# Moving part of the source-side block counting into the first edge-summing phase, and the rank masks onto the scalar engine

A Trainium2 kernel in raw Bass, reviewed for correctness before it was run.

## The reference

~~~python
import numpy as np
import jax
import jax.numpy as jnp
def _softmax(x, axis=-1):
    return jax.nn.softmax(x, axis=axis)
def _gelu(x):
    return jax.nn.gelu(x, approximate=True)
def _silu(x):
    return jax.nn.silu(x)
def _sigmoid(x):
    return jax.nn.sigmoid(x)
def _layernorm(x, axis=-1, eps=1e-05):
    m = jnp.mean(x, axis=axis, keepdims=True)
    v = jnp.var(x, axis=axis, keepdims=True)
    return (x - m) / jnp.sqrt(v + eps)
def _scatter_add(tgt, idx, src, axis=0):
    return tgt.at[idx].add(src)
def _segment_sum(src, seg, n):
    return jax.ops.segment_sum(src, seg, n)
kernel_name = 'mk_gnn_resnorm_d2_gnn_r8_f81ab7'
def setup_inputs(seed: int=0):
    np.random.seed(seed)
    _w = jnp.asarray
    def _rec_inputs():
        import jax
        import jax.numpy as jnp
        _gk = jax.random.key(seed)
        x = -6.415e-05 + 1 * jax.random.normal(jax.random.fold_in(_gk, 1), (6250, 256), jnp.float32)
        _s = jax.random.randint(jax.random.fold_in(_gk, 2), (50000,), 0, 6250, jnp.int32)
        _d = jax.random.randint(jax.random.fold_in(_gk, 3), (50000,), 0, 6250, jnp.int32)
        _loop = jnp.arange(6250, dtype=jnp.int32)
        src = jnp.concatenate([_s, _d, _loop])
        dst = jnp.concatenate([_d, _s, _loop])
        _o = jnp.argsort(dst, stable=True)
        src = src[_o]
        dst = dst[_o]
        edge_weight = jax.random.uniform(jax.random.fold_in(_gk, 13), (106250,), jnp.float32, 0.0, 0.999998)
        edge_weight_n2 = jax.random.uniform(jax.random.fold_in(_gk, 14), (106250,), jnp.float32, 0.0, 0.999998)
        return (x, src, dst, edge_weight, edge_weight_n2)
    x, src, dst, edge_weight, edge_weight_n2 = _rec_inputs()
    def _L0_gnn_setup():
        import jax, jax.numpy as jnp
        import numpy as np
        EPS = 1e-05
        def layer_norm(x, w, b):
            mu = jnp.mean(x, axis=-1, keepdims=True)
            d = x - mu
            var = jnp.mean(d * d, axis=-1, keepdims=True)
            return d * jax.lax.rsqrt(var + EPS) * w + b
        key = jax.random.key(seed)
        ks = jax.random.split(key, 16)
        N, E, D, B = (5000, 40000, 256, 64)
        s = 1.0 / np.sqrt(D)
        inp = {'node': jax.random.normal(ks[0], (N, D), dtype=jnp.float32), 'edge_index': jax.random.randint(ks[1], (2, E), 0, N, dtype=jnp.int32), 'edge_attr': jax.random.uniform(ks[2], (E,), dtype=jnp.float32), 'batch_ptr': jnp.sort(jax.random.randint(ks[3], (B + 1,), 0, N, dtype=jnp.int32)), 'W_rel': jax.random.normal(ks[4], (D, D), dtype=jnp.float32) * s, 'b_rel': jnp.zeros((D,), dtype=jnp.float32), 'W_root': jax.random.normal(ks[5], (D, D), dtype=jnp.float32) * s, 'ln1_w': jnp.ones((D,), dtype=jnp.float32), 'ln1_b': jnp.zeros((D,), dtype=jnp.float32), 'W1': jax.random.normal(ks[6], (D, D), dtype=jnp.float32) * s, 'b1': jnp.zeros((D,), dtype=jnp.float32), 'ln2_w': jnp.ones((D,), dtype=jnp.float32), 'ln2_b': jnp.zeros((D,), dtype=jnp.float32), 'W2': jax.random.normal(ks[7], (D, D), dtype=jnp.float32) * s, 'b2': jnp.zeros((D,), dtype=jnp.float32)}
        return inp
    _L0_gnn_all = _L0_gnn_setup()
    _L0_gnn_in = {k: v for k, v in _L0_gnn_all.items() if k in ('batch_ptr', 'W_rel', 'b_rel', 'W_root', 'ln1_w', 'ln1_b', 'W1', 'b1', 'ln2_w', 'ln2_b', 'W2', 'b2')}
    del _L0_gnn_all
    def _L1_gnn_setup():
        import jax, jax.numpy as jnp
        import numpy as np
        N_NODES = 12500
        N_EDGES = 100000
        DIM = 256
        EPS = 1e-05
        key = jax.random.key(seed)
        ks = jax.random.split(key, 12)
        H = DIM
        s = 1.0 / np.sqrt(H)
        s2 = 1.0 / np.sqrt(2 * H)
        return {'feat': jax.random.normal(ks[0], (N_NODES, DIM), dtype=jnp.float32), 'src': jax.random.randint(ks[1], (N_EDGES,), 0, N_NODES, dtype=jnp.int32), 'dst': jax.random.randint(ks[2], (N_EDGES,), 0, N_NODES, dtype=jnp.int32), 'iw': jax.random.uniform(ks[3], (N_EDGES,), dtype=jnp.float32), 'ow': jax.random.uniform(ks[4], (N_EDGES,), dtype=jnp.float32), 'gamma': jnp.ones((DIM,), jnp.float32), 'beta': jnp.zeros((DIM,), jnp.float32), 'W_in': jax.random.uniform(ks[5], (H, H), jnp.float32, -s, s), 'b_in': jax.random.uniform(ks[6], (H,), jnp.float32, -s, s), 'W_out': jax.random.uniform(ks[7], (H, H), jnp.float32, -s, s), 'b_out': jax.random.uniform(ks[8], (H,), jnp.float32, -s, s), 'W_x2i': jax.random.uniform(ks[9], (2 * H, 2 * H), jnp.float32, -s2, s2), 'b_x2i': jax.random.uniform(ks[10], (2 * H,), jnp.float32, -s2, s2), 'W_h2h': jax.random.uniform(ks[11], (H, 2 * H), jnp.float32, -s, s)}
    _L1_gnn_all = _L1_gnn_setup()
    _L1_gnn_in = {k: v for k, v in _L1_gnn_all.items() if k in ('gamma', 'beta', 'W_in', 'b_in', 'W_out', 'b_out', 'W_x2i', 'b_x2i', 'W_h2h')}
    del _L1_gnn_all
    return {'x': x, 'src': src, 'dst': dst, 'edge_weight': edge_weight, 'edge_weight_n2': edge_weight_n2, 'L0_gnn_batch_ptr': _L0_gnn_in['batch_ptr'], 'L0_gnn_W_rel': _L0_gnn_in['W_rel'], 'L0_gnn_b_rel': _L0_gnn_in['b_rel'], 'L0_gnn_W_root': _L0_gnn_in['W_root'], 'L0_gnn_ln1_w': _L0_gnn_in['ln1_w'], 'L0_gnn_ln1_b': _L0_gnn_in['ln1_b'], 'L0_gnn_W1': _L0_gnn_in['W1'], 'L0_gnn_b1': _L0_gnn_in['b1'], 'L0_gnn_ln2_w': _L0_gnn_in['ln2_w'], 'L0_gnn_ln2_b': _L0_gnn_in['ln2_b'], 'L0_gnn_W2': _L0_gnn_in['W2'], 'L0_gnn_b2': _L0_gnn_in['b2'], 'L1_gnn_gamma': _L1_gnn_in['gamma'], 'L1_gnn_beta': _L1_gnn_in['beta'], 'L1_gnn_W_in': _L1_gnn_in['W_in'], 'L1_gnn_b_in': _L1_gnn_in['b_in'], 'L1_gnn_W_out': _L1_gnn_in['W_out'], 'L1_gnn_b_out': _L1_gnn_in['b_out'], 'L1_gnn_W_x2i': _L1_gnn_in['W_x2i'], 'L1_gnn_b_x2i': _L1_gnn_in['b_x2i'], 'L1_gnn_W_h2h': _L1_gnn_in['W_h2h']}
def reference(x, src, dst, edge_weight, edge_weight_n2, L0_gnn_batch_ptr, L0_gnn_W_rel, L0_gnn_b_rel, L0_gnn_W_root, L0_gnn_ln1_w, L0_gnn_ln1_b, L0_gnn_W1, L0_gnn_b1, L0_gnn_ln2_w, L0_gnn_ln2_b, L0_gnn_W2, L0_gnn_b2, L1_gnn_gamma, L1_gnn_beta, L1_gnn_W_in, L1_gnn_b_in, L1_gnn_W_out, L1_gnn_b_out, L1_gnn_W_x2i, L1_gnn_b_x2i, L1_gnn_W_h2h):
    import jax
    import jax.numpy as jnp
    def _L0_gnn_ref(node, edge_index, edge_attr, batch_ptr, W_rel, b_rel, W_root, ln1_w, ln1_b, W1, b1, ln2_w, ln2_b, W2, b2):
        import jax, jax.numpy as jnp
        import numpy as np
        EPS = 1e-05
        def layer_norm(x, w, b):
            mu = jnp.mean(x, axis=-1, keepdims=True)
            d = x - mu
            var = jnp.mean(d * d, axis=-1, keepdims=True)
            return d * jax.lax.rsqrt(var + EPS) * w + b
        N = node.shape[0]
        src, dst = (edge_index[0], edge_index[1])
        msg = node[src] * edge_attr[:, None]
        agg = jax.ops.segment_sum(msg, dst, num_segments=N)
        cnt = jax.ops.segment_sum(jnp.ones_like(edge_attr), dst, num_segments=N)
        agg = agg / jnp.maximum(cnt, 1.0)[:, None]
        h = agg @ W_rel.T + b_rel + node @ W_root.T
        h = jax.nn.relu(layer_norm(h @ W1.T + b1, ln1_w, ln1_b))
        h = jax.nn.relu(layer_norm(h @ W2.T + b2, ln2_w, ln2_b))
        return h
    def _L1_gnn_ref(feat, src, dst, iw, ow, gamma, beta, W_in, b_in, W_out, b_out, W_x2i, b_x2i, W_h2h):
        import jax, jax.numpy as jnp
        import numpy as np
        N_NODES = 12500
        N_EDGES = 100000
        DIM = 256
        EPS = 1e-05
        N = feat.shape[0]
        num_steps = 1
        mean = jnp.mean(feat, axis=0)
        var = jnp.var(feat, axis=0)
        h = (feat - mean) * jax.lax.rsqrt(var + EPS) * gamma + beta
        for _ in range(num_steps):
            feat_in = h @ W_in + b_in
            feat_out = h @ W_out + b_out
            a_in = jax.ops.segment_sum(feat_in[src] * iw[:, None], dst, num_segments=N)
            a_out = jax.ops.segment_sum(feat_out[dst] * ow[:, None], src, num_segments=N)
            a = jnp.concatenate((a_in, a_out), axis=1)
            xi = a @ W_x2i + b_x2i
            hh = h @ W_h2h
            i_i, i_n = jnp.split(xi, 2, axis=1)
            h_i, h_n = jnp.split(hh, 2, axis=1)
            input_gate = jax.nn.sigmoid(i_i + h_i)
            new_gate = jnp.tanh(i_n + h_n)
            h = new_gate + input_gate * (h - new_gate)
        return h
    edge_index = jnp.stack([src, dst])
    x = _layernorm(x + _L0_gnn_ref(x, edge_index, edge_weight, L0_gnn_batch_ptr, L0_gnn_W_rel, L0_gnn_b_rel, L0_gnn_W_root, L0_gnn_ln1_w, L0_gnn_ln1_b, L0_gnn_W1, L0_gnn_b1, L0_gnn_ln2_w, L0_gnn_ln2_b, L0_gnn_W2, L0_gnn_b2), axis=-1)
    x = _layernorm(x + _L1_gnn_ref(x, src, dst, edge_weight, edge_weight_n2, L1_gnn_gamma, L1_gnn_beta, L1_gnn_W_in, L1_gnn_b_in, L1_gnn_W_out, L1_gnn_b_out, L1_gnn_W_x2i, L1_gnn_b_x2i, L1_gnn_W_h2h), axis=-1)
    return x
_drawn_inputs = setup_inputs
def setup_inputs(seed=0):
    import zlib
    import numpy as np
    out = dict(_drawn_inputs(seed))
    spreads = {'L0_gnn_b_rel': (0.0, 0.1),
     'L0_gnn_ln1_w': (1.0, 0.2),
     'L0_gnn_ln1_b': (0.0, 0.1),
     'L0_gnn_b1': (0.0, 0.1),
     'L0_gnn_ln2_w': (1.0, 0.2),
     'L0_gnn_ln2_b': (0.0, 0.1),
     'L0_gnn_b2': (0.0, 0.1),
     'L1_gnn_gamma': (1.0, 0.2),
     'L1_gnn_beta': (0.0, 0.1)}
    factors = {'L1_gnn_b_x2i': 7.408}
    for name, (base, spread) in spreads.items():
        noise = np.random.default_rng([zlib.crc32(name.encode()), seed]).standard_normal(out[name].shape)
        drawn = base * np.exp(spread * noise) if base else spread * noise
        out[name] = jnp.asarray(drawn.astype(out[name].dtype))
    for name, factor in factors.items():
        out[name] = (out[name] * factor).astype(out[name].dtype)
    return out
~~~

## The kernel before

This version passed the check below.

Parts that the change does not touch are left out, as marked.

~~~python
import concourse.bass as bass
from concourse import mybir
from contextlib import ExitStack
F32 = mybir.dt.float32
I32 = mybir.dt.int32
BF16 = mybir.dt.bfloat16
ALU = mybir.AluOpType
ACT = mybir.ActivationFunctionType
AX = mybir.AxisListType
ENG = mybir.EngineType
N = 6250
E = 106250
D = 256
P = 128
EPS = 1e-5
NB = -(-N // P)
NP = NB * P
LAST = N - (NB - 1) * P
UN = 8
NC = -(-E // (P * 2 * UN)) * 2 * UN
NS = -(-(NC + NB - 1) // (2 * UN)) * 2 * UN
IT = NS // (2 * UN)
TJ = -(-(NS + 12) // P)
TW = TJ * P
F = 3
AW = D + 2
KT = D // P
RING = 4
HOTS = 8
LAG = 6
AHEAD = 12
SG = 4
NR = NS + 16
BW = 56
assert BW >= IT >= NB
def build(nc, a, out):
    ctx = ExitStack()
    with ctx:
        def sb(name, shape, dt=F32):
            return ctx.enter_context(nc.sbuf_tensor(name, shape, dt))
        sems = []
        def sem(name):
            s = ctx.enter_context(nc.semaphore(name))
            sems.append(s)
            return s
        y_dram = nc.dram_tensor("y_nodes", (NP, D), F32, kind="Internal").ap()
        part_dram = nc.dram_tensor("gate_parts", (NP, 2 * D), F32, kind="Internal").ap()
        list_dram = {k: nc.dram_tensor(f"{k}_list", (P * NS, F), I32, kind="Internal").ap() for k in ("dst", "src")}
# ... lines 49 to 142 left out
        ps = [ctx.enter_context(nc.psum_tensor(f"ps{k}", [P, 512], F32)) for k in range(8)]
# ... lines 144 to 175 left out
        C_MSG, C_MM, C_ADD = 2 * UN, RING, RING
# ... lines 177 to 211 left out
        def tile_loads_r(sp, t, h):
            sp.wait_ge(d["o_stats"], t - 1)
            sp.dma_start(xs[:, h, :], a["x"][bass.ds(t * P, P), :]).then_inc(d[f"xs_loaded{h}"], 16)
            sp.dma_start(xT[:, h, :].rearrange("p (t n) -> p t n", t=KT),
                         a["xT"][:, :, bass.ds(t * P, P)]).then_inc(d[f"xs_loaded{h}"], 16)
        def y_store(sp, t, h):
            sp.wait_ge(d["y_ready"], t + 1)
            sp.dma_start(y_dram[bass.ds(t * P, P), :], yo[:, h, :]).then_inc(d[f"y_stored{h}"], 16)
        def p_load(sp, t):
            sp.dma_start(p_y, y_dram[bass.ds(t * P, P), :]).then_inc(d["p_y_loaded"], 16)
        def p_store(sp, t):
            sp.wait_ge(d["p_out_ready"], t + 2)
            sp.dma_start(part_dram[bass.ds(t * P, P), :], p_out).then_inc(d["p_out_stored"], 16)
            sp.wait_ge(d["p_out_stored"], 16 * t + 16)
            sp.sem_inc(d["p_out_free"], 1)
        def f_load(sp, t, q):
            sp.dma_start(yt[:, q, :], y_dram[bass.ds(t * P, P), :]).then_inc(d[f"f_loaded{q}"], 16)
            sp.dma_start(part[:, q, :], part_dram[bass.ds(t * P, P), :]).then_inc(d[f"f_loaded{q}"], 16)
        def out_store(sp, t, h):
            sp.wait_ge(d["f_out"], t + 1)
            sp.dma_start(out[bass.ds(t * P, P), :], fo[:, h, :]).then_inc(d[f"out_stored{h}"], 16)
        @block.sync
        def _(sp):
# ... lines 235 to 252 left out
            y_store(sp, NB - 1, 0)
            sp.wait_ge(s_exp, 2 * IT)
            reload_list(sp, "src")
            sp.wait_ge(d["y_stored0"], 16 * ((NB + 1) // 2))
# ... lines 257 to 281 left out
        def scatter_pool(pool, k):
# ... lines 283 to 285 left out
            def body(i):
                for h in range(2):
                    c = 2 * UN * i + UN * h
                    ge_(pool, s_sct[k][h], 16 * UN * i)
                    nc.gpsimd.tensor_copy(sc_s[:, h, :, :], src[:, bass.ds(c, UN), :]).then_inc(s_stg[k], 1)
                    nc.gpsimd.tensor_copy(pos_s[:, h, :], pos_i[:, bass.ds(c, UN)]).then_inc(s_stg[k], 1)
                    wait_apart(pool, s_stg[k], 4 * i + 2 * h + 2)
                    for j in range(UN):
                        nc.gpsimd.indirect_dma_start(
                            out=list_dram[k], out_offset=bass.IndirectOffsetOnAxis(ap=pos_s[:, h, j:j + 1], axis=0),
                            in_=sc_s[:, h, j, :], in_offset=None).then_inc(s_sct[k][h], 16)
            body(0)
            with pool.Fori(1, NC // (2 * UN)) as i:
# ... lines 299 to 313 left out
        def _(pool):
# ... lines 315 to 340 left out
            uns = pool.value_load(flag_i[0:1, 0:1], min_val=0, max_val=1)
            with pool.If(uns > 0):
                scatter_pool(pool, "dst")
            gather_pool(pool, a["x"], 0)
# ... lines 345 to 349 left out
            gather_pool(pool, y_dram, 2)
            def h_tile(t, q):
                pool.wait_ge(d[f"f_loaded{q}"], 8 * (t - q) + 32)
                nc.gpsimd.tensor_tensor(hh[:, q, :], yt[:, q, :], st_row[:, 0, :], ALU.mult).then_inc(s_hm, 1)
                pool.wait_ge(s_hm, t + 1)
                nc.gpsimd.tensor_tensor(hh[:, q, :], hh[:, q, :], st_row[:, 1, :], ALU.add).then_inc(d["h_ready"], 1)
            def rstd(t, h):
                pool.wait_ge(d["f_stats"], t + 3)
                nc.gpsimd.tensor_tensor(rsd[:, 4 + h:5 + h], mv[:, h, 1:2], epsc[:, :], ALU.add).then_inc(s_ve, 1)
                pool.wait_ge(s_ve, t + 1)
                nc.gpsimd.tensor_tensor(rsd[:, 6 + h:7 + h], rsd[:, 4 + h:5 + h], mhalf[:, :], ALU.pow).then_inc(d["f_rstd"], 1)
            pool.wait_ge(d["bn_rows_copied"], 1)
            h_tile(0, 0)
            h_tile(1, 1)
            def four(i):
                for u in range(4):
                    t = 4 * i + u
                    if not isinstance(t, int) or t + 2 < NB:
                        h_tile(t + 2, (u + 2) % 4)
                    rstd(t, u % 2)
            with pool.Fori(0, (NB - 1) // 4 - 1) as i:
                four(i)
            four((NB - 1) // 4 - 1)
            rstd(NB - 1, 0)
        def scale_act(act, phase, first=0, end=IT, extra=None):
            with act.Fori(first, end) as i:
                for s in range(2 * UN):
                    t = 2 * UN * i + s
                    act.wait_ge(s_gat[s], 16 * (IT * phase) + 16 * i + 16)
                    act.wait_ge(s_mm, phase * NS + t + 1)
                    nc.scalar.activation(msg[:, s % RING, 0:D + 1], g_row[:, s, :], ACT.Copy,
                                         scale=rec_s[:, s // UN, s % UN, 2:3].bitcast(F32)).then_inc(s_msg, 1)
                    if extra is not None:
                        extra(i, s)
        @block.scalar
        def _(act):
            raw_loads = [
                (wrel, a["W_rel"].rearrange("(t p) n -> p t n", p=P)),
                (wroot, a["W_root"].rearrange("(t p) n -> p t n", p=P)),
                (w1T, a["W1T"].rearrange("(t p) n -> p t n", p=P)),
                (w2T[:, :, :], a["W2T"].rearrange("(t p) n -> p t n", p=P)),
                (winT, a["W_inT"].rearrange("(t p) n -> p t n", p=P)),
                (woutT, a["W_outT"].rearrange("(t p) n -> p t n", p=P)),
                (wx, a["W_x2i"].rearrange("(t p) n -> p t n", p=P)),
                (wh[:, :, :], a["W_h2h"].rearrange("(t p) n -> p t n", p=P)),
                (brl[:, :], a["b_rel"]), (bio[:, 0, :], a["b_in"]), (bio[:, 1, :], a["b_out"]),
                (gb[:, 0, :], a["gamma"]), (gb[:, 1, :], a["beta"]), (bx[0:1, :], a["b_x2i"]),
                (b1r, a["b1"])]
            for k, n in enumerate(("ln1_w", "ln1_b", "ln2_w", "ln2_b", "b2")):
                raw_loads.append((rows[:, k, :], a[n].broadcast_to((P, D))))
            for t, v in raw_loads:
                act.dma_start(t, v).then_inc(s_wt, 16)
            def signs(first, end):
                with act.Fori(first, end) as b:
                    nc.scalar.activation(sign_o, blk["src"], ACT.Sign, bias=half_b[:, bass.ds(b, 1)],
                                         accum_out=sgn[:, bass.ds(b, 1)]).then_inc(s_sgn, 1)
                    act.wait_ge(s_sgn, b + 1)
            act.wait_ge(s_blk, 1)
            signs(0, 9)
            act.wait_ge(s_cst, 1)
            act.wait_ge(s_one, 1)
            act.wait_ge(s_wt, 16 * 20)
            nc.scalar.copy(sel3[:, 0, :, 0], bio[:, 0, :])
            nc.scalar.copy(sel3[:, 1, :, 1], bio[:, 1, :])
            for k in range(KT):
                ins = nc.scalar.activation(brb[:, k, :], ones[:, :], ACT.Copy, scale=brl[:, k:k + 1])
            ins.then_inc(s_fwc, 1)
            fused = [wP[:, :, :].rearrange("p t n -> p (t n)"), wQ[:, :, :].rearrange("p t n -> p (t n)"), cb[:, :],
                     b1w[:, 0, :], b1w[:, 1, :], b2w[:, 0, :], b2w[:, 1, :], r3[:, :]]
            for n, o in enumerate(fused):
                act.wait_ge(s_fw, n + 1)
                nc.scalar.copy(o, ps[4 + n % 2][0:o.shape[0], 0:o.shape[1]]).then_inc(s_fwc, 1)
            signs(9, NB)
            scale_act(act, 0)
            def a_tile(t, h):
                act.wait_ge(d["rc_ready"], t + 1)
                act.wait_ge(d["agg_transposed"], t + 1)
                nc.scalar.activation(aggS[:, h, :], acc_a[:, bass.ds(t * AW, D)], ACT.Copy,
                                     scale=rsd[:, h:h + 1]).then_inc(d["agg_scaled"], 1)
                act.wait_ge(d["agg_transposed"], t + 3)
                act.wait_ge(d["z1_ready"], t + 1)
                nc.scalar.copy(aggT[:, h, :], ps[0][:, 0:D]).then_inc(d["aggT_copied"], 1)
                act.wait_ge(d["z1_stats"], t + 1)
                nc.scalar.activation(rsd[:, 2 + h:3 + h], mv[:, h, 1:2], ACT.Sqrt, bias=epsc[:, 0:1]).then_inc(d["z1_std"], 1)
            def b_tile(t, h):
                act.wait_ge(d["z1_norm"], t + 1)
                nc.scalar.activation(u1[:, h, :], u1[:, h, :], ACT.Relu).then_inc(d["r1_relu"], 1)
                act.wait_ge(d["r1_transposed"], t + 1)
                act.wait_ge(d["z2_ready"], t + 1)
                nc.scalar.copy(rT[:, h, :], ps[2][:, 0:D]).then_inc(d["rT_copied"], 1)
                act.wait_ge(d["z2_stats"], t + 1)
                nc.scalar.activation(rsd[:, 4 + h:5 + h], mv[:, 2 + h, 1:2], ACT.Sqrt, bias=epsc[:, 0:1]).then_inc(d["z2_std"], 1)
                act.wait_ge(d["o_stats"], t + 1)
                nc.scalar.activation(rsd[:, 6 + h:7 + h], mv[:, 4 + h, 1:2], ACT.Sqrt, bias=epsc[:, 0:1]).then_inc(d["o_std"], 1)
            a_tile(0, 0)
            def pair(i):
                for h in (1, 0):
                    a_tile(2 * i + (2 - h), h)
# ... lines 448 to 450 left out
            act.wait_ge(d["bn_stats_ready"], 1)
            nc.scalar.activation(rsd[:, 8:8 + KT], fst[:, :, 1], ACT.Sqrt, bias=epsc[:, 0:1]).then_inc(d["bn_std"], 1)
            act.wait_ge(s_gdt, 1)
            scale_act(act, 1)
            def p_act(t, s):
                if s == 1:
                    act.wait_ge(s_rec, NS + AHEAD + NS // SG + 3)
                    act.wait_ge(s_add, C_ADD + 2 * NS)
                    act.wait_ge(d["p_transposed"], t + 1)
                    nc.scalar.copy(p_s1, acc_a[:, bass.ds(t * AW, D)]).then_inc(d["p_s1_staged"], 1)
                if s == 6:
                    act.wait_ge(d["p_transposed"], t + 2)
                    act.wait_ge(d["p_product"], t + 1)
                    nc.scalar.copy(p_yT, ps[4][:, 0:D])
                    nc.scalar.copy(p_s1T, ps[4][:, D:2 * D]).then_inc(d["p_copied"], 1)
                if s == 15:
                    act.wait_ge(d["p_product"], t + 2)
                    act.wait_ge(d["p_out_free"], t + 1)
                    nc.scalar.copy(p_out, ps[5][:, :]).then_inc(d["p_out_ready"], 1)
            scale_act(act, 2, 0, NB, p_act)
            scale_act(act, 2, NB, IT)
            def s_tile(t, h):
                ge_(act, d["f_transposed"], t - 1)
                nc.scalar.copy(s2S[:, h, :], acc_b[:, bass.ds(t * AW, D)]).then_inc(d["s2_staged"], 1)
            def c_tile(t, h):
                act.wait_ge(d["f_transposed"], t + 1)
# ... lines 477 to 498 left out
            g_tile(NB - 1, 0)
        def steps_pe(pe, phase, first=0, end=IT, extra=None):
            with pe.Fori(first, end) as i:
                for s in range(2 * UN):
# ... lines 503 to 506 left out
                    nc.tensor.matmul(ps[s % RING][:, 0:AW], oneh[:, s % HOTS, :], msg[:, s % RING, :],
                                     start=True, stop=True).then_inc(s_mm, 1)
                    if extra is not None:
                        extra(i, s)
        @block.tensor
        def _(pe):
            pe.wait_ge(s_cst, 1)
            def totals(n):
                pe.wait_ge(s_cnt, n + 1)
                nc.tensor.matmul(ps[6][:, 0:BW], ones[:, :], cnt[:, :], start=True, stop=True)
                nc.tensor.matmul(ps[6][:, 64:64 + BW], ltri[:, :], cnt[:, :], start=True, stop=True).then_inc(s_tot, 1)
                if n == 0:
                    pe.wait_ge(s_flt, 1)
                    nc.tensor.matmul(ps[6][:, 128:129], ones[:, :], bad[:, :], start=True, stop=True).then_inc(s_tot, 1)
                pe.wait_ge(s_tr, n + 1)
                for j in range(TJ):
                    last = nc.tensor.matmul(ps[6 + j // 4][:, j % 4 * P:(j % 4 + 1) * P],
                                            stp[:, TJ + j:TJ + j + 1].broadcast_to((P, P)), ident[:, :], start=True, stop=True)
                for j in range(TJ if n == 0 else 0):
                    last = nc.tensor.matmul(ps[2 + j // 4][0:1, j % 4 * P:(j % 4 + 1) * P], stp[:, j:j + 1], ident[:, :],
                                            start=True, stop=True)
                last.then_inc(s_trd, 1)
            pe.wait_ge(s_wt, 16 * 20)
            pe.wait_ge(s_fwc, 1)
            for q, lhs in enumerate((wrel, wroot)):
                for m in range(KT):
                    for k in range(KT):
                        last = nc.tensor.matmul(ps[4 + q][:, m * D:(m + 1) * D], lhs[:, k, m * P:(m + 1) * P], w1T[:, k, :],
                                                start=(k == 0), stop=(k == KT - 1))
                last.then_inc(s_fw, 1)
            pe.wait_ge(s_fwc, 2)
            for k in range(KT):
                nc.tensor.matmul(ps[4][:, 0:D], brb[:, k, :], w1T[:, k, :], start=(k == 0), stop=False)
            nc.tensor.matmul(ps[4][:, 0:D], ones[0:1, :], b1r, start=False, stop=True).then_inc(s_fw, 1)
            for n in range(2 * KT):
                q, m = n // KT, n % KT
                pe.wait_ge(s_fwc, 3 + n)
                for k in range(KT):
                    last = nc.tensor.matmul(ps[4 + (n + 1) % 2][:, :], (winT, woutT)[q][:, k, m * P:(m + 1) * P], wx[:, q * KT + k, :],
                                            start=(k == 0), stop=(k == KT - 1))
                last.then_inc(s_fw, 1)
            pe.wait_ge(s_fwc, 3 + 2 * KT)
            for q in range(2):
                for k in range(KT):
                    nc.tensor.matmul(ps[4 + (2 * KT + 1) % 2][0:3, :], sel3[:, q, k, :], wx[:, q * KT + k, :], start=(q == 0 and k == 0), stop=False)
            nc.tensor.matmul(ps[4 + (2 * KT + 1) % 2][0:3, :], one3[0:1, :], bx[0:1, :], start=False, stop=True).then_inc(s_fw, 1)
            totals(0)
            steps_pe(pe, 0, 0, 1)
            totals(1)
            steps_pe(pe, 0, 1, IT)
            def a_tile(t, h):
                pe.wait_ge(d["agg_scaled"], t + 1)
                pe.wait_ge(d["aggT_copied"], t + 1)
                for k in range(KT):
                    last = nc.tensor.transpose(ps[0][:, k * P:(k + 1) * P], aggS[:, h, k * P:(k + 1) * P], ident[:, :])
                last.then_inc(d["agg_transposed"], 1)
                pe.wait_ge(d[f"xs_loaded{h}"], 16 * t + (16 if h else 32))
                pe.wait_ge(d["aggT_copied"], t + 2)
                pe.wait_ge(d["z1_stats"], t)
                for k in range(KT):
                    nc.tensor.matmul(ps[1][:, 0:D], xT[:, h, k * P:(k + 1) * P], wQ[:, k, :], start=(k == 0), stop=False)
                for k in range(KT):
                    last = nc.tensor.matmul(ps[1][:, 0:D], aggT[:, h, k * P:(k + 1) * P], wP[:, k, :], start=False, stop=(k == KT - 1))
                last.then_inc(d["z1_ready"], 1)
            def b_tile(t, h):
                pe.wait_ge(d["r1_relu"], t + 1)
                pe.wait_ge(d["rT_copied"], t)
                for k in range(KT):
                    last = nc.tensor.transpose(ps[2][:, k * P:(k + 1) * P], u1[:, h, k * P:(k + 1) * P], ident[:, :])
                last.then_inc(d["r1_transposed"], 1)
                pe.wait_ge(d["rT_copied"], t + 1)
                pe.wait_ge(d["z2_stats"], t)
                for k in range(KT):
                    last = nc.tensor.matmul(ps[3][:, 0:D], rT[:, h, k * P:(k + 1) * P], w2T[:, k, :], start=(k == 0), stop=(k == KT - 1))
# ... lines 581 to 594 left out
            for q in range(2):
                for k in range(KT):
                    last = nc.tensor.matmul(ps[5][:, q * D + k * P:q * D + (k + 1) * P], spread[q][:, k, :], ident[:, :],
                                            start=True, stop=True)
            n = 0
            for q, wt in enumerate((b1w, b2w, wh)):
# ... lines 601 to 604 left out
            pe.wait_ge(s_gdt, 1)
            steps_pe(pe, 1)
            def p_pe(t, s):
                if s == 4:
                    pe.wait_ge(d["p_y_loaded"], 16 * t + 16)
                    pe.wait_ge(d["p_s1_staged"], t + 1)
                    pe.wait_ge(d["p_copied"], t + 1)
                    for q, v in enumerate((p_y, p_s1)):
                        for k in range(KT):
# ... lines 614 to 616 left out
                for n, (lhs, wt, k) in enumerate([(l, w, k) for l, w in ((p_yT, wh), (p_s1T, b1w)) for k in range(KT)]):
                    if s == 8 + n:
                        if n == 0:
                            pe.wait_ge(d["p_copied"], t + 2)
                            pe.wait_ge(d["p_out_ready"], t + 1)
                        last = nc.tensor.matmul(ps[5][:, :], lhs[:, k * P:(k + 1) * P], wt[:, k, :],
                                                start=(n == 0), stop=(n == 2 * KT - 1))
                        if n == 2 * KT - 1:
                            last.then_inc(d["p_product"], 1)
            steps_pe(pe, 2, 0, NB, p_pe)
            steps_pe(pe, 2, NB, IT)
            def c_tile(t, h):
                ge_(pe, d["f_copied_act"], t - 1)
# ... lines 630 to 635 left out
            def m_tile(t, h, q):
                pe.wait_ge(d[f"f_loaded{q}"], 8 * (t - q) + 32)
                pe.wait_ge(d["gates_ready"], t + 1)
                nc.tensor.matmul(ps[2 + h][:, :], ident[:, :], part[:, q, :], start=True, stop=False)
                pe.wait_ge(d["f_copied_act"], t + 1)
                pe.wait_ge(d["f_copied_dve"], t + 1)
                for k in range(KT):
                    nc.tensor.matmul(ps[2 + h][:, :], s2T[:, h, k * P:(k + 1) * P], b2w[:, k, :], start=False, stop=False)
                nc.tensor.matmul(ps[2 + h][:, :], r3T[:, h, :], r3[:, :], start=False, stop=True).then_inc(d["f_product"], 1)
            c_tile(0, 0)
            def four(i):
# ... lines 647 to 649 left out
            four(0)
            with pe.Fori(1, (NB - 1) // 4) as i:
                four(i)
            m_tile(NB - 1, 0, (NB - 1) % 4)
        @block.vector
        def _(dve):
            v = nc.vector
            chain = [0, 0]
            def link(ins, apart=False):
                chain[0] += 1
                ins.then_inc(s_dve, 1)
                if apart:
                    wait_apart(dve, s_dve, chain[1] + chain[0])
                else:
                    dve.wait_ge(s_dve, chain[1] + chain[0])
            class looped:
                def __init__(self, n, per):
                    self.n, self.per = n, per
                def start(self, i):
                    self.at = chain[0]
                    chain[1] = i * self.per
                def end(self):
                    assert chain[0] - self.at == self.per, (chain[0] - self.at)
                    chain[0] = self.at + self.n * self.per
                    chain[1] = 0
            for s, c in ((s_msg, C_MSG), (s_mm, C_MM), (s_add, C_ADD), (d["agg_transposed"], 2),
                         (d["z1_ready"], 2), (d["z2_ready"], 2), (d["aggT_copied"], 1), (d["f_stats"], 2),
                         (d["f_product"], 2), (d["gates_ready"], 2), (d["p_transposed"], 1), (d["p_product"], 1),
                         (d["p_out_free"], 1), (d["p_out_ready"], 1), (d["p_copied"], 1)):
                dve.sem_inc(s, c)
            dve.wait_ge(s_cst, 1)
            v.tensor_copy(node_f[:, :], node_i[:, :])
            v.tensor_copy(blk_f[:, :], blk_i[:, :])
            v.tensor_copy(t_f[:, :], t_i[:, :])
            v.memset(cnt[:, :], 0.0)
            v.memset(sgn[:, :], 0.0)
            v.memset(off["dst"][:, :], 0.0)
            v.memset(off["src"][:, :], 0.0)
            v.memset(stp[:, :], 0.0)
            v.memset(tw[:, :, :], 0.0)
            link(v.memset(rank_p, 0.0))
            v.memset(one3[0:1, 2:3], 1.0).then_inc(s_one, 1)
            link(v.tensor_scalar(half_b[:, :], blk_f[:, :], -1.0, 0.5, ALU.mult, ALU.add))
            link(v.tensor_scalar(one_b[:, :], blk_f[:, :], -1.0, None, ALU.mult))
            def records(k, key_i, row_i, wt):
                r = lists()[k][0]
                link(v.tensor_copy(r[:, 0:NC, 0], row_i))
                if k == "dst":
                    link(v.tensor_copy(r[:, 0:NC, 1].bitcast(F32), key_i))
                else:
                    link(v.tensor_single_scalar(shr, key_i, P - 1, ALU.bitwise_and))
                    link(v.tensor_copy(r[:, 0:NC, 1].bitcast(F32), shr))
                link(v.tensor_copy(r[:, 0:NC, 2].bitcast(F32), wt))
            def counts(k, first, n):
                for u in range(n):
                    link(v.tensor_scalar(hits, blk[k], blk_f[:, bass.ds(first + u, 1)], None, ALU.is_equal, ALU.add,
                                         accum_out=cnt[:, bass.ds(first + u, 1)]))
            def blocks_of(k, key_i):
                link(v.tensor_single_scalar(shr, key_i, 7, ALU.arith_shift_right))
                link(v.tensor_copy(blk[k], shr))
            def shifted(o, x):
                link(v.tensor_copy(twi[:, :], x))
                link(v.tensor_single_scalar(twi[:, :], twi[:, :], 7, ALU.arith_shift_right))
                link(v.tensor_copy(o, twi[:, :]))
            def step_tables(k, n):
                T = lambda q: tw[:, q, :]
                tot, nsA, ns, inc, first, D_, E_, fc, lc, tmp = (T(q) for q in range(10))
                link(v.tensor_copy(tot, ps[6][:, 0:BW]))
                link(v.tensor_scalar(tmp, tot, 127.0, None, ALU.add))
                shifted(nsA, tmp)
                if k == "dst":
                    link(v.tensor_tensor_scan(E_, tot, tot, 0.0, ALU.add, ALU.max))
                    link(v.tensor_tensor(tmp, E_, tot, ALU.subtract))
                    shifted(fc, tmp)
                    link(v.tensor_scalar(tmp, E_, 1.0, None, ALU.subtract))
                    shifted(lc, tmp)
                    link(v.tensor_tensor(ns, lc, fc, ALU.subtract))
                    link(v.tensor_scalar(tmp, tot, 1.0, None, ALU.min))
                    link(v.scalar_tensor_tensor(ns, ns, 1.0, tmp, ALU.add, ALU.mult))
                    link(v.tensor_tensor(tmp, nsA, ns, ALU.subtract))
                    link(v.scalar_tensor_tensor(ns, tmp, flag[:, 0:1], ns, ALU.mult, ALU.add))
# ... lines 731 to 760 left out
                link(v.memset(bad[:, :], 0.0))
            def rank_block(k, b):
                link(v.tensor_scalar(mask, blk[k], blk_f[:, bass.ds(b, 1)], None, ALU.is_equal))
                link(v.tensor_tensor_scan(scan, mask, mask, off[k][:, bass.ds(b, 1)], ALU.add, ALU.max), True)
# ... lines 765 to 778 left out
            CU = 7
# ... lines 780 to 815 left out
            def sum_steps(k, acc, phase, ranges):
# ... lines 817 to 821 left out
                def stage_one(chunk, slot):
                    v.tensor_copy(rec_s[:, slot // UN, slot % UN, :],
                                  rec_a[:, bass.ds(chunk, 1), :].rearrange("p o f -> p (o f)")).then_inc(s_rec, 1)
                def stage_some(t, slot):
                    src = rec_b if k == "dst" else rec_a
                    v.tensor_copy(rec_s[:, slot // UN, slot % UN:slot % UN + SG, :], src[:, bass.ds(t, SG), :]).then_inc(s_rec, 1)
                def hot(t, slot):
                    node = rec_s[:, slot // UN, slot % UN, 1:2].bitcast(F32)
                    o = oneh[:, slot % HOTS, :]
                    if k == "dst":
                        v.tensor_scalar(o, node_f[:, :], step_n[:, bass.ds(t, 1)], node, ALU.add, ALU.is_equal).then_inc(s_oh, 1)
                    else:
                        v.tensor_scalar(o, node_f[:, :], node, None, ALU.is_equal).then_inc(s_oh, 1)
                if phase == 0:
                    dve.wait_ge(s_dead, 32)
# ... lines 837 to 846 left out
                def body(i):
                    for h in range(2):
# ... lines 849 to 852 left out
                        for j in range(UN):
                            t = UN * g + j
                            s = UN * h + j
                            if phase == 0 and j == 0:
                                dve.wait_ge(s_rec, t + UN)
                                v.tensor_copy(rec_b[:, bass.ds(t, UN), :], rec_s[:, h, :, :]).then_inc(s_exp, 1)
                            dve.wait_ge(s_mm, phase * NS + t + LAG - HOTS + 1 + RING)
                            if phase == 0:
                                dve.wait_ge(s_rec, t + LAG + 1)
                            else:
                                dve.wait_ge(s_rec, staged + 4 * i + (s + LAG) // SG + 1)
                            hot(t + LAG, (s + LAG) % (2 * UN))
                            if phase == 0:
                                if j == UN - (AHEAD - UN):
                                    dve.wait_ge(s_exp, g + 1)
                                stage_one(chunks[j], (s + AHEAD) % (2 * UN))
                            elif (s + LAG) % SG == 0:
                                stage_some(t + LAG + SG, (s + LAG + SG) % (2 * UN))
                            dve.wait_ge(s_add, phase * NS + t + RING)
                            dve.wait_ge(s_mm, phase * NS + t + RING + 1)
                            o = acc[:, bass.ds(blocks[j] * AW, AW)]
                            v.tensor_tensor(o, o, ps[s % RING][:, 0:AW], ALU.add).then_inc(s_add, 1)
                for first, end, extra, per, after in ranges:
                    lp = looped(end - first, per)
                    with dve.Fori(first, end) as i:
                        lp.start(i - first if first else i)
                        body(i)
                        if extra is not None:
                            extra(i)
                        lp.end()
                    if after is not None:
                        after()
            def src_tables():
                dve.wait_ge(s_sgn, NB)
                link(v.tensor_scalar(sgn[:, 0:NB], sgn[:, 0:NB], float(NC), 0.5, ALU.add, ALU.mult))
                link(v.tensor_tensor(cnt[:, 0:NB], sgn[:, 0:NB], sgn[:, 1:NB + 1], ALU.subtract))
                dve.sem_inc(s_cnt, 1)
                dve.wait_ge(s_tot, 3)
                step_tables("src", 1)
            def src_records():
                dve.wait_ge(s_in["w2"], 16)
                records("src", src_i, dst_i, w2_f)
            dve.wait_ge(s_az, 2)
            sum_steps("dst", acc_a, 0, (
                (0, 1, None, 0, src_tables),
                (1, NB + 1, lambda i: rank_block("src", i - 1), 3, src_records),
                (NB + 1, IT, None, 0, None)))
            positions("src")
            def norm(o, z, q, w, b, rs):
                link(v.reciprocal(rsd[:, rs:rs + 1], rsd[:, rs:rs + 1]))
                link(v.scalar_tensor_tensor(z, z, mv[:, q, 0:1], w, ALU.subtract, ALU.mult))
                return v.scalar_tensor_tensor(o, z, rsd[:, rs:rs + 1], b, ALU.mult, ALU.add)
            def count_tile(t, h):
                ge_(dve, d["agg_scaled"], t)
                link(v.tensor_scalar(rsd[:, h:h + 1], acc_a[:, bass.ds(t * AW + D + 1, 1)], 1.0, None, ALU.max))
                v.reciprocal(rsd[:, h:h + 1], rsd[:, h:h + 1]).then_inc(d["rc_ready"], 1)
            def a_tile(t, h):
                count_tile(t, h)
                dve.wait_ge(d["z1_ready"], t + 3)
                link(v.tensor_tensor(zs1, ps[1][:, 0:D], cb[:, :], ALU.add))
                link(v.bn_stats(st6[:, h, :], zs1), True)
                v.bn_aggr(mv[:, h, :], st6[:, h, :]).then_inc(d["z1_stats"], 1)
                dve.wait_ge(d["z1_std"], t + 1)
                ge_(dve, d["r1_transposed"], t - 1)
                norm(u1[:, h, :], zs1, h, rows[:, 0, :], rows[:, 1, :], 2 + h).then_inc(d["z1_norm"], 1)
            def b_tile(t, h):
                dve.wait_ge(d["z2_ready"], t + 3)
                link(v.tensor_tensor(zs2, ps[3][:, 0:D], rows[:, 4, :], ALU.add))
                link(v.bn_stats(st6[:, 2 + h, :], zs2), True)
                v.bn_aggr(mv[:, 2 + h, :], st6[:, 2 + h, :]).then_inc(d["z2_stats"], 1)
                dve.wait_ge(d["z2_std"], t + 1)
                link(norm(zs2, zs2, 2 + h, rows[:, 2, :], rows[:, 3, :], 4 + h))
                link(v.scalar_tensor_tensor(zs2, zs2, 0.0, xs[:, h, :], ALU.max, ALU.add))
                link(v.bn_stats(st6[:, 4 + h, :], zs2), True)
                v.bn_aggr(mv[:, 4 + h, :], st6[:, 4 + h, :]).then_inc(d["o_stats"], 1)
                dve.wait_ge(d["o_std"], t + 1)
                link(v.reciprocal(rsd[:, 6 + h:7 + h], rsd[:, 6 + h:7 + h]))
                ge_(dve, d[f"y_stored{h}"], 8 * t - (8 if h else 0))
                v.tensor_scalar(yo[:, h, :], zs2, mv[:, 4 + h, 0:1], rsd[:, 6 + h:7 + h], ALU.subtract, ALU.mult).then_inc(d["y_ready"], 1)
            def y_stats(t, last):
                dve.wait_ge(d["y_transposed"], t + 1)
                m = LAST if last else P
                for k in range(KT):
                    ins = v.bn_stats(stats[:, k, bass.ds(t, 1), :].rearrange("p o c -> p (o c)"), ps[4][:, k * P:k * P + m])
                ins.then_inc(d["y_statted"], 1)
            PER = 2 * (1 + 2 + 2 + 2 + 3 + 1 + 1 + 1)
# ... lines 939 to 945 left out
            lp = looped((NB - 1) // 2 - 1, PER)
            with dve.Fori(1, (NB - 1) // 2) as i:
                lp.start(i - 1)
                pair(i)
                lp.end()
            b_tile(NB - 1, 0)
            y_stats(NB - 1, True)
# ... lines 953 to 988 left out
            def s_tile(t, h):
                ge_(dve, d["f_transposed"], t - 1)
                v.tensor_copy(rs3s[:, h, :], rs3[:, bass.ds(t, 1), :].rearrange("p o c -> p (o c)")).then_inc(d["rs3_staged"], 1)
            def c_tile(t, h):
                dve.wait_ge(d["f_transposed"], t + 1)
# ... lines 994 to 1005 left out
            def n_tile(t, h):
                dve.wait_ge(d["f_rstd"], t + 1)
                ge_(dve, d[f"out_stored{h}"], 8 * t - (8 if h else 0))
                v.tensor_scalar(fo[:, h, :], oo[:, h, :], mv[:, h, 0:1], rsd[:, 6 + h:7 + h], ALU.subtract, ALU.mult).then_inc(d["f_out"], 1)
            link(v.tensor_copy(rs3s[:, 0, :], rs3[:, 0, :]))
            dve.sem_inc(d["rs3_staged"], 1)
# ... lines 1012 to 1033 left out
def kernel(**inputs):
# ... lines 1035 to 1063 left out
    ins = {k: nc.dram_tensor(k, v.shape, mybir.dt.from_np(v.dtype), kind="ExternalInput").ap() for k, v in arrays.items()}
    out = nc.dram_tensor("out", (N, D), F32, kind="ExternalOutput").ap()
# ... lines 1066 to 1069 left out
~~~

## The change

The change takes work for the source-sorted edge list off the startup path and off the vector engine. The scalar engine does 32 of the sign sums before the first phase and the rest in four slots of each of its first five trips. In the next 49 trips it builds each block's 0/1 mask with Abs and Relu, so the vector engine only scans and merges ranks. The source table step moves from after trip 0 to after trip 4 on the tensor and vector engines alike.

~~~diff
--- before.py
+++ after.py
@@ -370,8 +370,11 @@
             with pool.Fori(0, (NB - 1) // 4 - 1) as i:
                 four(i)
             four((NB - 1) // 4 - 1)
             rstd(NB - 1, 0)
+        SIGNS = 32
+        SIGN_IT = 5
+        SIGN_PER = -(-(NB - SIGNS) // SIGN_IT)
         def scale_act(act, phase, first=0, end=IT, extra=None):
             with act.Fori(first, end) as i:
                 for s in range(2 * UN):
                     t = 2 * UN * i + s
@@ -399,14 +402,14 @@
                 raw_loads.append((rows[:, k, :], a[n].broadcast_to((P, D))))
             for t, v in raw_loads:
                 act.dma_start(t, v).then_inc(s_wt, 16)
             def signs(first, end):
-                with act.Fori(first, end) as b:
-                    nc.scalar.activation(sign_o, blk["src"], ACT.Sign, bias=half_b[:, bass.ds(b, 1)],
-                                         accum_out=sgn[:, bass.ds(b, 1)]).then_inc(s_sgn, 1)
-                    act.wait_ge(s_sgn, b + 1)
-            act.wait_ge(s_blk, 1)
-            signs(0, 9)
+                for b in range(first, end):
+                    sign(b)
+            def sign(b):
+                nc.scalar.activation(sign_o, blk["src"], ACT.Sign, bias=half_b[:, bass.ds(b, 1)],
+                                     accum_out=sgn[:, bass.ds(b, 1)]).then_inc(s_sgn, 1)
+                act.wait_ge(s_sgn, b + 1)
             act.wait_ge(s_cst, 1)
             act.wait_ge(s_one, 1)
             act.wait_ge(s_wt, 16 * 20)
             nc.scalar.copy(sel3[:, 0, :, 0], bio[:, 0, :])
@@ -418,10 +421,23 @@
                      b1w[:, 0, :], b1w[:, 1, :], b2w[:, 0, :], b2w[:, 1, :], r3[:, :]]
             for n, o in enumerate(fused):
                 act.wait_ge(s_fw, n + 1)
                 nc.scalar.copy(o, ps[4 + n % 2][0:o.shape[0], 0:o.shape[1]]).then_inc(s_fwc, 1)
-            signs(9, NB)
-            scale_act(act, 0)
+            act.wait_ge(s_blk, 1)
+            signs(0, SIGNS)
+            def sign_act(i, s):
+                if s % 4 == 1 and s // 4 < SIGN_PER:
+                    sign(SIGNS + SIGN_PER * i + s // 4)
+            def mask_act(i, s):
+                if s == 3:
+                    act.wait_ge(s_rnk, i - SIGN_IT + 1)
+                    nc.scalar.activation(mask, blk["src"], ACT.Abs, bias=one_b[:, bass.ds(i - SIGN_IT, 1)]).then_inc(s_mska, 1)
+                if s == 7:
+                    act.wait_ge(s_mska, i - SIGN_IT + 1)
+                    nc.scalar.activation(mask, mask, ACT.Relu, scale=-1.0, bias=1.0).then_inc(s_msk, 1)
+            scale_act(act, 0, 0, SIGN_IT, sign_act)
+            scale_act(act, 0, SIGN_IT, SIGN_IT + NB, mask_act)
+            scale_act(act, 0, SIGN_IT + NB, IT)
             def a_tile(t, h):
                 act.wait_ge(d["rc_ready"], t + 1)
                 act.wait_ge(d["agg_transposed"], t + 1)
                 nc.scalar.activation(aggS[:, h, :], acc_a[:, bass.ds(t * AW, D)], ACT.Copy,
@@ -550,11 +566,11 @@
                 for k in range(KT):
                     nc.tensor.matmul(ps[4 + (2 * KT + 1) % 2][0:3, :], sel3[:, q, k, :], wx[:, q * KT + k, :], start=(q == 0 and k == 0), stop=False)
             nc.tensor.matmul(ps[4 + (2 * KT + 1) % 2][0:3, :], one3[0:1, :], bx[0:1, :], start=False, stop=True).then_inc(s_fw, 1)
             totals(0)
-            steps_pe(pe, 0, 0, 1)
+            steps_pe(pe, 0, 0, SIGN_IT)
             totals(1)
-            steps_pe(pe, 0, 1, IT)
+            steps_pe(pe, 0, SIGN_IT, IT)
             def a_tile(t, h):
                 pe.wait_ge(d["agg_scaled"], t + 1)
                 pe.wait_ge(d["aggT_copied"], t + 1)
                 for k in range(KT):
@@ -674,9 +690,9 @@
                     chain[1] = 0
             for s, c in ((s_msg, C_MSG), (s_mm, C_MM), (s_add, C_ADD), (d["agg_transposed"], 2),
                          (d["z1_ready"], 2), (d["z2_ready"], 2), (d["aggT_copied"], 1), (d["f_stats"], 2),
                          (d["f_product"], 2), (d["gates_ready"], 2), (d["p_transposed"], 1), (d["p_product"], 1),
-                         (d["p_out_free"], 1), (d["p_out_ready"], 1), (d["p_copied"], 1)):
+                         (s_rnk, 1), (d["p_out_free"], 1), (d["p_out_ready"], 1), (d["p_copied"], 1)):
                 dve.sem_inc(s, c)
             dve.wait_ge(s_cst, 1)
             v.tensor_copy(node_f[:, :], node_i[:, :])
             v.tensor_copy(blk_f[:, :], blk_i[:, :])
@@ -882,22 +898,29 @@
                         lp.end()
                     if after is not None:
                         after()
             def src_tables():
-                dve.wait_ge(s_sgn, NB)
-                link(v.tensor_scalar(sgn[:, 0:NB], sgn[:, 0:NB], float(NC), 0.5, ALU.add, ALU.mult))
+                dve.wait_ge(s_sgn, SIGNS + SIGN_PER * SIGN_IT)
+                link(v.tensor_scalar(sgn[:, 0:NB + 1], sgn[:, 0:NB + 1], float(NC), 0.5, ALU.add, ALU.mult))
                 link(v.tensor_tensor(cnt[:, 0:NB], sgn[:, 0:NB], sgn[:, 1:NB + 1], ALU.subtract))
                 dve.sem_inc(s_cnt, 1)
                 dve.wait_ge(s_tot, 3)
                 step_tables("src", 1)
+            def rank_src(i):
+                b = i - SIGN_IT
+                dve.wait_ge(s_msk, b + 1)
+                wait_apart(dve, s_rnk, b + 1)
+                link(v.tensor_tensor_scan(scan, mask, mask, off["src"][:, bass.ds(b, 1)], ALU.add, ALU.max), True)
+                v.copy_predicated(rank_p, mask.bitcast(I32), scan).then_inc(s_rnk, 1)
             def src_records():
                 dve.wait_ge(s_in["w2"], 16)
                 records("src", src_i, dst_i, w2_f)
             dve.wait_ge(s_az, 2)
             sum_steps("dst", acc_a, 0, (
-                (0, 1, None, 0, src_tables),
-                (1, NB + 1, lambda i: rank_block("src", i - 1), 3, src_records),
-                (NB + 1, IT, None, 0, None)))
+                (0, SIGN_IT, None, 0, src_tables),
+                (SIGN_IT, SIGN_IT + NB, rank_src, 1, src_records),
+                (SIGN_IT + NB, IT, None, 0, None)))
+            dve.wait_ge(s_rnk, NB + 1)
             positions("src")
             def norm(o, z, q, w, b, rs):
                 link(v.reciprocal(rsd[:, rs:rs + 1], rsd[:, rs:rs + 1]))
                 link(v.scalar_tensor_tensor(z, z, mv[:, q, 0:1], w, ALU.subtract, ALU.mult))
~~~

## The check

The check is the build for the chip, then a run in the instruction-level simulator with its race detector on. The run must end, and the outputs must be finite and agree with the reference within bounds. The ways it can end:

A. it passes
B. a data race: two accesses to the same memory (SBUF, PSUM or DRAM) that nothing orders, a PSUM bank conflict among them
C. a semaphore race: a wait that different increments can meet, or an increment or clear that is not ordered with a wait and can change what the wait sees
D. deadlock or hang: instructions wait on each other for ever, whether the build finds the cycle, the simulator stops, or the run times out
E. NaN or inf turns up in an output or on the way
F. wrong values: finite, but they differ from the reference by more than the check allows
G. a read of memory that was never written or still holds another tile's data, or an access out of bounds
H. the build refuses the kernel: no space, an operand or instruction that the hardware rules do not allow, or a check of the builder such as low-precision accumulation
I. the chip stops the program with an error

## The review, before the run

Constants from the code: NB = 49, NC = 832, NS = 880, IT = 55, BW = 56, SIGN_PER = ceil(17/5) = 4.

**Sign counts.** `signs(0, SIGNS)` covers b = 0..31. `sign_act` fires at s = 1, 5, 9, 13 of trips 0..4 with b = 32 + 4i + s//4, so 32..51. That gives 52 increments of `s_sgn`, and `src_tables` waits for 32 + 20 = 52. The last sign is at trip 4, s = 13. The vector engine cannot finish trip 4 without message 79, which the scalar engine issues later, so the wait is met.

**Column NB.** `sgn[:, 49]` used to stay at its memset zero. It now holds a Sign sum of −832 when no key lies in block 49 or above, and the widened scaling `sgn[:, 0:NB + 1]` maps that to 0. `cnt[48]` is unchanged. If padding keys lay in block 49 or above, they would drop out of `cnt[48]`, as the equality count already does for dst.

**Bounds.** Columns 50 and 51 of `half_b` and `sgn` are used by a Sign for the first time. Their declarations are not shown. `assert BW >= IT >= NB` suggests tables 56 wide, which holds index 51.

**Mask handshake.**
- `s_rnk` starts at 1.
- In trip i with b = i−5, the scalar engine waits for `s_rnk` ≥ b+1, meaning the merge of b−1 is complete. It writes Abs, waits on `s_mska`, then writes Relu and raises `s_msk`.
- `rank_src` waits for `s_msk` ≥ b+1 before the scan, so the read follows the write.
- The next Abs waits for b+2, which only this block's `copy_predicated` supplies, so the overwrite follows the read.
- `wait_apart(dve, s_rnk, b + 1)` also protects `scan` and `rank_p` from the previous merge.
- The total is 1 + 49 = 50, matched by `dve.wait_ge(s_rnk, NB + 1)` before `positions`.

**Deadlock.** The scalar engine blocks in trip i+1 at s = 3 for `rank_src` of trip i. That needs matmul 16i+15, whose message is already issued. The vector body needs no later message. For `totals(1)`, PE has finished steps 0..79 and waits for `s_cnt` = 2. The vector engine raises it after trip 4, then waits for `s_tot` = 3. Both sides split at SIGN_IT. The scalar engine can run ahead to message 83 and the first mask's Abs, and neither needs `totals(1)`.

**Ranges.** Both engines use 0–5, 5–54 and 54–55, so all 55 trips run. `rank_src` makes one `link` call, matching `per` = 1. The other ranges make none.

**Numerics.** Abs gives |blk − b|, because `one_b` is −b. `scale=-1.0, bias=1.0` under Relu gives exactly 1 or 0, so the I32 bitcast predicate behaves like the old equality mask. Sign sums are small integers.

**PSUM.** `totals(1)` uses banks 6 and 7 and the steps use 0–3. The dst-only transposes into banks 2 and 3 stay in `totals(0)`.

**Startup order.** The fused copies no longer follow a wait on `s_blk`. They depend only on constants, weights and PE. `blk["src"]` is still read after `s_blk`.

**Late merge.** The last merge is not waited on before `src_records`. Its first op writes the record list, and that op's `link` orders the later write of `shr`.

**Least trusted place.** `sign_o`, `mask` and `blk["src"]` look like views into shared storage, and their lifetimes move. `sign_o` is now written during trips 0–4, and the scalar engine touches `mask` and reads `blk["src"]` up to trip 53. In the old version `sign_o` already ran beside the dst counting and the first gathers without ordering. It therefore cannot share bytes with the counting and gather buffers. A tile buffer preloaded by the sync queue remains a small possibility. The declarations of `s_rnk`, `s_msk` and `s_mska` are not shown. `one_b` has no visible use in the old version, which suggests that support for these masks was already there.

A 82%, B 6%, C 1%, D 2%, E 1%, F 3%, G 2%, H 3%, I 0%.

Forecast: A

## The result

The version passed the check.

## An earlier try

An earlier version of this change failed with a data race:

~~~text
RaceCondition: Single-core race (core 0)
WRITE(src_list) without proper synchronization with prior op WRITE(src_list) that updates src_scattered0 to 192, but this WRITE only waited on src_scattered0 >= 128. Both are SDMA packets (numbered per (queue, engine) ring, over the whole run, in the order their producers registered them): prior is packet #899 on SWDGE queue 0 (qPoolDynamic) engine 0; current is packet #904 on SWDGE queue 0 (qPoolDynamic) engine 11: different SDMA engines of one queue, and nothing but a waited semaphore orders packets across engines. Remedy: wait the earlier DMA's semaphore before issuing the later one, or kee [cut]
Prior Instruction I-751 :  PL DMACopy out=[dt.int32@src_list_set:[[3, 112640], [1, 3]]] in=[dt.int32@sc_s_set+9:[[48, 128], [1, 3]], dt.int32@pos_s_set+3:[[16, 128], [1, 1]], R[Pool_last_index_749]] queue=qPoolDynamic mode=Copy oob_is_err=True cce_op=AluOpType.bypass single_packet=False ant_dge_precooked=False  update:S[src_scattered0]+=16
[cut]
~~~

From that version to this one:

~~~diff
--- before.py
+++ after.py
@@ -894,37 +894,38 @@
                         lp.start(i - first if first else i)
                         body(i)
                         if extra is not None:
                             extra(i)
                         lp.end()
                     if after is not None:
                         after()
             def src_tables():
                 dve.wait_ge(s_sgn, SIGNS + SIGN_PER * SIGN_IT)
-                link(v.tensor_scalar(sgn[:, 0:NB], sgn[:, 0:NB], float(NC), 0.5, ALU.add, ALU.mult))
+                link(v.tensor_scalar(sgn[:, 0:NB + 1], sgn[:, 0:NB + 1], float(NC), 0.5, ALU.add, ALU.mult))
                 link(v.tensor_tensor(cnt[:, 0:NB], sgn[:, 0:NB], sgn[:, 1:NB + 1], ALU.subtract))
                 dve.sem_inc(s_cnt, 1)
                 dve.wait_ge(s_tot, 3)
                 step_tables("src", 1)
             def rank_src(i):
                 b = i - SIGN_IT
                 dve.wait_ge(s_msk, b + 1)
                 wait_apart(dve, s_rnk, b + 1)
                 link(v.tensor_tensor_scan(scan, mask, mask, off["src"][:, bass.ds(b, 1)], ALU.add, ALU.max), True)
                 v.copy_predicated(rank_p, mask.bitcast(I32), scan).then_inc(s_rnk, 1)
             def src_records():
                 dve.wait_ge(s_in["w2"], 16)
                 records("src", src_i, dst_i, w2_f)
             dve.wait_ge(s_az, 2)
             sum_steps("dst", acc_a, 0, (
                 (0, SIGN_IT, None, 0, src_tables),
                 (SIGN_IT, SIGN_IT + NB, rank_src, 1, src_records),
                 (SIGN_IT + NB, IT, None, 0, None)))
+            dve.wait_ge(s_rnk, NB + 1)
             positions("src")
             def norm(o, z, q, w, b, rs):
                 link(v.reciprocal(rsd[:, rs:rs + 1], rsd[:, rs:rs + 1]))
                 link(v.scalar_tensor_tensor(z, z, mv[:, q, 0:1], w, ALU.subtract, ALU.mult))
                 return v.scalar_tensor_tensor(o, z, rsd[:, rs:rs + 1], b, ALU.mult, ALU.add)
             def count_tile(t, h):
                 ge_(dve, d["agg_scaled"], t)
                 link(v.tensor_scalar(rsd[:, h:h + 1], acc_a[:, bass.ds(t * AW + D + 1, 1)], 1.0, None, ALU.max))
                 v.reciprocal(rsd[:, h:h + 1], rsd[:, h:h + 1]).then_inc(d["rc_ready"], 1)
~~~

## Which parts matter

Each of these was run through the same check:

- the change without its part at lines 422 to 556 (from `signs(9, NB)`) of the kernel before: failed with a data race ("RaceCondition: Single-core race (core 0) / READ(acc_b) without proper synchronization with prior op WRITE(acc_b) which is DVE instruction #17, but this READ is only synchronized with DVE instructions through #11. / Prior Instruction I-2953 : DVE TensorCopy wait:S[vector_chain]>=6 out=[dt.bfloat16@acc_b_set+14976:[[25284, 128], [1, 832]]] in=[dt.int32@acc_b_set+9984:[[12642, 128], [1, 832]]]  update:S[vector_chain]++1")
- the change without its part at lines 892 to 899 (from `def src_records():`) of the kernel before: deadlocked ("DeadlockException: Deadlock detected! / simulate(): machine quiescent with 12 timeline(s) still parked — deadlock: /   core 0 I-1375: parked on SemWait { wait: SyncWait { sync_type: semaphore, id: 155, ant_name: Some("step_multiplied"), wait_mode: sem_ge_reg, wait_value: None, wait_reg: Some("Activation_tmp_1372") }, receive_overhead_ns: 8 }")

## Why

**The extra sign column.** The old loop stopped at b = 48, so `sgn[:, 49]` kept its memset zero, the right count of keys in block 49 or above. The new grid runs 32 + 4 · 5 = 52 signs, so columns 49 to 51 are written. With no key at or above block 49, column 49 holds −832. `sgn[:, 0:NB + 1]` turns that into (−832 + 832) · 0.5 = 0, and `cnt[48]` is right. The last real node, 6249, lies in block 48; the padding keys' value is left out.

The earlier try scaled only `sgn[:, 0:NB]`. Under the same assumption, `cnt[48]` came out 832 too high in every partition, and the wrong counts feed the `ltri` totals and the table step.

Its race fits bad positions. The printed scatter raises `src_scattered0` to 192 = 16 · 12. Eight of those come from `body(0)`, so it is the fourth of trip 1, h = 0, which agrees with `pos_s_set+3`. Scatters within a batch are not ordered with each other. That is harmless only while their rows differ, and the report means that two hit the same bytes. How inflated counts become equal rows lies in parts left out.

**The last merge.** The same step also added `dve.wait_ge(s_rnk, NB + 1)`: 1 preset plus 49 merges makes 50. Without it, `positions` could follow the last `copy_predicated` with no wait on that instruction's own semaphore. Later vector instructions are waited on in between, and the detector speaks of being synchronized "through #11", so they may already cover the merge. The two edits were not run apart. The column is the likelier cause of the scatter race, but that is not settled.

**Where the table step splits.** The run without the part from `def src_records():` bears on this. It also lacks `rank_src`, but the printed wait of the scalar engine is on `step_multiplied`, not on a mask semaphore. There the vector engine's code runs trip 0, then `src_tables`, which waits for 52 signs. The scalar engine's code gives 32 signs before the loop and the other 20 behind messages of trips 0 to 4. Its messages wait on `s_mm`; matmuls wait for the banks to be drained (the PE waits are left out); the adds from step 16 on come after `src_tables` in vector order. If a matmul needs the add four steps earlier, adds 0–15 allow matmuls up to 19 and messages up to 23. That gives 32 + 4 + 2 = 38 signs. The vector engine waits for signs and the scalar engine, parked on `step_multiplied`, for matmuls. The passing version puts `src_tables` after trip 4, and `totals(1)` moves with it.

**The moved `s_blk` wait.** The run without the part from `signs(9, NB)` has lost the wait on `s_blk` and the first nine signs. It failed on a read of `acc_b` after a bf16 write of 832 columns. That write has the shape of `v.tensor_copy(blk[k], shr)`, so `blk["src"]` very likely lives in `acc_b`'s storage. The report does not print the reader; it is most likely a Sign activation. In the passing version `act.wait_ge(s_blk, 1)` stands directly before `signs(0, SIGNS)`.

**The mask round trip.** Abs waits for `s_rnk` ≥ b + 1 (merge b − 1 done), Relu for `s_mska`, the scan for `s_msk`. A finished mask is therefore not overwritten by the next Abs before its merge has read it. An unset `s_rnk` would hang the first Abs; dropping Abs's wait would expose `mask` to an overwrite. Neither was run.

## On a chip

No chip run is shown. The merge predicate needs `mask` to be exactly zero off the block, so Abs must not fall below 1 there and Relu must give exactly 0 for inputs at or below 0; the scan also needs exactly 1 on the block. The Trainium skill's "ScalarE: Activation LUTs" page gives both a 1-ULP generation budget, which is a target for the tables and not a promise for these inputs. Whether moving the work saves time is also open, since nothing shown times either version.

## The review in hindsight

The forecast was right. The most useful step was the paragraph on column NB. It noticed that column 49 now receives −832 where it used to stay zero, and that the widened scaling maps it back to 0. The earlier try lacked that scaling, and the final `s_rnk` wait as well. The check that "Both sides split at SIGN_IT" also matched a run: with the vector engine's split left at trip 0 and `rank_src` left out, the kernel deadlocked.

The review named shared storage as the least trusted place. The race in the run without the `signs(9, NB)` part bears out only that `blk["src"]` is very likely such a view, since the bytes lie in `acc_b`; the race itself most likely comes from the lost wait on `s_blk`, not from sharing. Its one-line check that `blk["src"]` "is still read after `s_blk`" closes that case.

It listed the final `s_rnk` wait only as a total that matches, without saying what the line protects. That is a small gap, and no run shows whether the line is needed by itself.

## What to carry to other kernels

When a loop is rounded up to a regular grid, check every extra element it now writes: a cell that used to rely on its initial value may need the same scaling as its neighbours. When work moves from before a pipelined loop into its trips, move every consumer's split point past the trip that produces the last item, and count how far the producer can get while the consumer is stopped. A race between scatters of one batch can come from wrong index values rather than a lost wait, so check the counts that feed the positions too.
